# A change to a kernel

A Trainium2 kernel in Tile. Each change is traced through the code before it is run; then its result is given, and at the end why.

## The inputs

From the reference program:

~~~python
kernel_name = 'mk_perceiver_d2_seqx_r4_71cb23'
~~~

The reference program's inputs, by name, type and shape:

~~~text
x: float32 [2, 256, 256]
ctx_512: float32 [2, 4096, 128]
L0_xattn_Wq: float32 [256, 256]
L0_xattn_Wkv: float32 [512, 128]
L0_xattn_Wo: float32 [256, 256]
L0_attn_conv_w: float32 [256, 1, 4]
L0_attn_conv_b: float32 [256]
L0_attn_A: float32 [256, 16]
L0_attn_Bp_w: float32 [16, 256]
L0_attn_Bp_b: float32 [16]
L0_attn_Cp_w: float32 [16, 256]
L0_attn_Cp_b: float32 [16]
L0_attn_D: float32 [256]
L0_attn_gate_w: float32 [256, 256]
L0_attn_gate_b: float32 [256]
L0_attn_out_w: float32 [256, 256]
L0_attn_out_b: float32 [256]
L0_attn_ln_g: float32 [256]
L0_attn_ln_b: float32 [256]
L0_ffn_w_freq_real: float32 [256, 256]
L0_ffn_w_freq_imag: float32 [256, 256]
L0_ffn_bias: float32 [256]
L1_xattn_Wq: float32 [256, 256]
L1_xattn_bq: float32 [256]
L1_xattn_Wk: float32 [128, 256]
L1_xattn_bk: float32 [256]
L1_xattn_Wv: float32 [128, 256]
L1_xattn_bv: float32 [256]
L1_attn_wq: float32 [256, 256]
L1_attn_bq: float32 [256]
L1_attn_wk: float32 [256, 256]
L1_attn_bk: float32 [256]
L1_attn_wv: float32 [256, 256]
L1_attn_bv: float32 [256]
L1_attn_wo: float32 [256, 256]
L1_attn_bo: float32 [256]
L1_ffn_W1: float32 [8, 1024, 256]
L1_ffn_W2: float32 [8, 256, 1024]
L1_ffn_Wr: float32 [8, 256]
~~~

## The kernel

This version passes the check below. Parts that the changes do not touch are left out, as marked.

~~~python
import math
from contextlib import ExitStack
from itertools import chain
import concourse.bass as bass
import concourse.tile as tile
from concourse import mybir
from concourse.masks import make_identity
F32 = mybir.dt.float32
AF = mybir.ActivationFunctionType
ALU = mybir.AluOpType
AX = mybir.AxisListType
P = 128
B, NQ, D = 2, 256, 256
NT = B * NQ // P
NC, CD = 4096, 128
H, DH = 16, 16
NG = 4
VW = DH + 1
NS = 16
E, FF = 8, 1024
NF = FF // P
TOP_Q = min(NQ, max(1, int(math.log(NQ))))
TOP_E = 2
EPS = 1e-5
BOUND = -1.0
LOWEST = -3.0e38
ORDER = "".join(
# ... lines 28 to 40 left out
def perceiver(tc: tile.TileContext, d: dict, out: bass.AP):
    with ExitStack() as ctx:
        again = layers(ctx, tc, d, out, general=False)
    with tc.If(again > 0):
        with ExitStack() as ctx:
            layers(ctx, tc, d, out, general=True)
def layers(ctx: ExitStack, tc: tile.TileContext, d: dict, out: bass.AP, general: bool):
    nc = tc.nc
    pool = lambda name, bufs: tc.tile_pool(name=name, bufs=bufs)
    const = ctx.enter_context(pool("const", 1))
    acts = ctx.enter_context(pool("acts", 1))
    small = ctx.enter_context(pool("small", 4))
    big = ctx.enter_context(pool("big", 1))
    first_banks = ExitStack()
    psum = lambda name, bufs: first_banks.enter_context(
        tc.tile_pool(name=name, bufs=bufs, space=bass.MemoryType.PSUM)
    )
    ps2, ps1, psa = psum("ps2", 3), psum("ps1", 1), psum("psa", 1)
    def bank(name):
        return ps1.tile([P, 512], F32, tag="bank", name=name)
    def large(tag, name):
        return big.tile([P, 4096], F32, tag=tag, name=name)
    def banks(name):
        return ps2.tile([P, 2, 512], F32, tag="banks", name=name)
    ident = const.tile([P, P], F32, tag="ident", name="ident")
    make_identity(nc, ident)
    negm = const.tile([P, 2, 4, 32], F32, tag="negm", name="negm")
    nc.gpsimd.memset(negm, 0.0)
    def load(name, shape, src, eng=None):
        t = const.tile(shape, F32, tag=name, name=name)
        (eng or nc.sync).dma_start(out=t, in_=src)
        return t
    def load_w(name, eng=None):
        src = d[name]
        k, n = src.shape
        return load(name, [P, k // P, n], src.rearrange("(c p) n -> p c n", p=P), eng)
# ... lines 77 to 79 left out
    one0 = const.tile([P, 1], F32, tag="one0", name="one0")
# ... lines 81 to 84 left out
    def load_ctxT(b, c, eng):
        s = slice(c * NC // 4, (c + 1) * NC // 4)
        eng.dma_start(out=ctxT[b][:, s], in_=d["ctxT"][b, :, s])
# ... lines 88 to 92 left out
    cols = const.tile([P, 2, d["cols"].shape[1]], F32, tag="cols", name="cols")
    wo0, bcw, gate_w, out_w, x1_wq, x1_wkT, x1_wv, a1_wq, a1_wk, a1_wv, a1_wo, wr = (
        const.tile([P, d[n].shape[0] // P, d[n].shape[1]], F32, tag=n, name=n)
# ... lines 96 to 100 left out
    bcb = const.tile([P, 2 * NS], F32, tag="l0_bcb", name="l0_bcb")
    nrow = d["rows"].shape[0]
    rows = const.tile([P, nrow, D], F32, tag="rows", name="rows")
    a1_qb = const.tile([P, NG], F32, tag="a1_qb", name="a1_qb")
    a1_kb = const.tile([P, NG], F32, tag="a1_kb", name="a1_kb")
    def late(t, *src):
        def load(behind):
            nc.gpsimd.tensor_copy(t[:, 0, :1] if len(t.shape) == 3 else t[:, :1], behind)
            for o, i in src:
                nc.gpsimd.dma_start(out=o, in_=i)
        return load
    def ctxT1(c):
        o = ctxT[1][:, c * NC // 4 : (c + 1) * NC // 4]
        return late(o, (o, d["ctxT"][1, :, c * NC // 4 : (c + 1) * NC // 4]))
    LATE = [ctxT1(c) for c in range(4)] + [
# ... lines 116 to 133 left out
        def __init__(self, engine):
            self.engine = engine
        def __getattr__(self, name):
            def call(*args, **kw):
                i = getattr(self.engine, name)(*args, **kw)
                return tc.keep_in_program_order(i) if in_order[0] else i
            return call
    te, ve, se = Engine(nc.tensor), Engine(nc.vector), Engine(nc.scalar)
    def rstd_of(mv):
        n = mv.shape[1]
        r = small.tile([P, n], F32, tag="rstd", name="rstd")
        ve.tensor_scalar_add(r, mv[:, :, 1], EPS)
        ve.reciprocal(r, r)
        yield
        se.activation(r, r, AF.Sqrt)
        yield
        return r
    def rstd_by_vector(mv):
        n = mv.shape[1]
        v = small.tile([P, n], F32, tag="rstd", name="var")
        r = small.tile([P, n], F32, tag="rstd", name="rstd")
        t = small.tile([P, n], F32, tag="rstd", name="rt")
        ve.tensor_scalar_add(v, mv[:, :, 1], EPS)
        i32 = mybir.dt.int32
        ve.tensor_scalar(r.bitcast(i32), v.bitcast(i32), -0.5, float(0x5F3759DF), ALU.mult, ALU.add)
        yield
        for _ in range(4):
            ve.scalar_tensor_tensor(t, r, -0.5, r, ALU.mult, ALU.mult)
            ve.tensor_mul(t, t, v)
            ve.scalar_tensor_tensor(r, t, 1.5, r, ALU.add, ALU.mult)
            yield
        return r
    def normalised(src, dst, rstd_of=rstd_of):
        n = src.shape[1]
        st = small.tile([P, n, 6], F32, tag="bnst", name="bnst")
        mv = small.tile([P, n, 2], F32, tag="bnmv", name="bnmv")
# ... lines 170 to 174 left out
        for t in range(n):
            ve.tensor_scalar(
                dst[:, t, :], src[:, t, :], mv[:, t, 0:1], r[:, t : t + 1], ALU.subtract, ALU.mult
            )
            yield
    def turned(src, dst, ps):
        for c in range(2):
            for t in range(2):
                te.transpose(
                    ps[:, c * NQ + t * P : c * NQ + (t + 1) * P], src[:, t, c * P : (c + 1) * P], ident
                )
        yield
        se.copy(dst.rearrange("p c n -> p (c n)"), ps)
        yield
    XN = lambda b: acts.tile([P, 2, D], F32, tag=f"xn{b}", name=f"xn{b}")
    XNT = lambda b: acts.tile([P, 2, NQ], F32, tag=f"xnT{b}", name=f"xnT{b}")
    def of(b):
        return x[:, 2 * b : 2 * b + 2, :]
    def project(ps, w, cs, src):
        for c in range(2):
            te.matmul(ps, lhsT=w[:, c, cs], rhs=src[:, c, :], start=(c == 0), stop=(c == 1))
    def project_rows(ps, src, t, w):
        for c in range(2):
            te.matmul(
                ps, lhsT=src[:, c, t * P : (t + 1) * P], rhs=w[:, c, :], start=(c == 0), stop=(c == 1)
            )
    def lowest_of(m, negm):
        for qt in range(2):
            ve.tensor_scalar_mul(negm[:, qt, :, 0], m(qt), -1.0)
    def lower(q, negm, ps):
        for qt in range(2):
            te.transpose(
                ps[:, qt * P : (qt + 1) * P], negm[:, qt, :, :].rearrange("p j r -> p (j r)"), ident
            )
        yield
        ve.tensor_tensor(q, q, ps[:, :NQ], ALU.add)
        yield
    def add_rows(b, src, w, bank):
        srcT = XNT(b)
        yield from turned(src, srcT, bank("ps_tr"))
        ps = bank("ps_wo")
        for t in range(2):
            project_rows(ps[:, t * D : (t + 1) * D], srcT, t, w)
            yield
        ve.tensor_tensor(of(b), of(b), ps.rearrange("p (t e) -> p t e", t=2), ALU.add)
        yield
    NB = 2 * E - 1
    ALWAYS = E + 4
    DIRECT = 3
    STORED = ALWAYS - 2
    route = ctx.enter_context(pool("route", 1))
    above = route.tile([P, P], F32, tag="above", name="above")
    ones = route.tile([P, P], F32, tag="ones", name="ones")
    first_slot = route.tile([P, E], F32, tag="first_slot", name="first_slot")
    rank = route.tile([P, E], F32, tag="rank", name="rank")
    further = route.tile([P, E - 1], F32, tag="further", name="further")
    dram = ctx.enter_context(tc.tile_pool(name="dram", bufs=1, space=bass.MemoryType.DRAM))
    x_slots = dram.tile([NB * P, D], F32, tag="x_slots", name="x_slots")
    y_slots = dram.tile([STORED * P, D], F32, tag="y_slots", name="y_slots")
# ... lines 234 to 246 left out
    spectral = const.tile([P, 2, D], F32, tag="l0_wk", name="spectral")
    decay = const.tile([P, 2, NS], F32, tag="decay", name="decay")
    sp, U, STATE = {}, {}, {}
    def spectral_loads():
        m = large("K0", "sp").rearrange("p (i c n) -> p i c n", i=8, c=2)
        for i, name in enumerate(("wr", "wi", "cos", "sin", "ncos", "reT", "nimT")):
            sp[name] = m[:, i, :, :]
            if i < 4:
                nc.sync.dma_start(out=sp[name], in_=d["l0_" + name].rearrange("(c p) n -> p c n", p=P))
    def spectral_matrix(bank):
        def product(terms, dst, scale):
            ps = bank("ps_f")
            for i in range(2):
                for n, (l, r) in enumerate(terms):
                    for c in range(2):
                        te.matmul(
                            ps[:, i * D : (i + 1) * D], lhsT=l[:, c, i * P : (i + 1) * P], rhs=r[:, c, :],
                            start=(n == 0 and c == 0), stop=(n == len(terms) - 1 and c == 1),
                        )
                    yield
            se.mul(dst.rearrange("p i n -> p (i n)"), ps, scale)
            yield
# ... lines 269 to 275 left out
    qk_b = const.tile([P, 4], F32, tag="qk_b", name="qk_b")
    def context_maps(bank):
        ps = bank("ps_wqT")
# ... lines 279 to 286 left out
        ps = bank("ps_maps")
# ... lines 288 to 307 left out
    def state_prologue(b, bank):
        yield from add_rows(b, O[b], wo0, bank)
        xn = XN(b)
        yield from normalised(of(b), xn, rstd_of if b else rstd_by_vector)
        xnT = XNT(b)
        yield from turned(xn, xnT, bank("ps_tr"))
        yield
        main = large("P", "states") if b else big.tile([P, 4368], F32, tag="V0", name="states")
# ... lines 316 to 338 left out
        for c in range(2):
            for k in range(1, 4):
                ve.scalar_tensor_tensor(
                    u[:, c, k:], xnT[:, c, : NQ - k], cols[:, c, CONV_W + 3 - k : CONV_W + 4 - k], u[:, c, k:],
                    ALU.mult, ALU.add,
                )
                yield
        if b == 0:
            minus = small.tile([P, 2, 2], F32, tag="minus", name="minus")
# ... lines 348 to 352 left out
            ):
# ... lines 354 to 360 left out
                for c in range(2):
                    ve.scalar_tensor_tensor(o[:, c, :], z[:, c, :], cols[:, c, col : col + 1], e[:, c, :], ALU.add, ALU.mult)
                yield
        else:
# ... lines 365 to 372 left out
        ps = bank("ps_ut")
# ... lines 374 to 389 left out
    def state_loop(b, bank, by_vector):
# ... lines 391 to 393 left out
        IN = {}
        def weighted(n):
            for t in range(2):
                se.mul(a["ub"][n % 2][:, t, :], ut[:, t, :], bcT[:, t, n : n + 1])
        def into(n):
            IN[n] = bank("ps_in")
            for t in range(2):
                for c in range(2):
                    te.transpose(
                        IN[n][:, c * NQ + t * P : c * NQ + (t + 1) * P],
                        a["ub"][n % 2][:, t, c * P : (c + 1) * P], ident,
                    )
        def scan(n):
            for c in range(2):
                ve.tensor_tensor_scan(
                    a["h"][n % 3][:, c, :], decay[:, c, n : n + 1].to_broadcast([P, NQ]),
                    IN[n][:, c * NQ : (c + 1) * NQ], 0.0, ALU.mult, ALU.add,
                )
        def outof(n):
# ... lines 413 to 419 left out
            for t in range(2):
# ... lines 421 to 423 left out
                elif n:
                    ve.scalar_tensor_tensor(yT[:, t, :], o, w, yT[:, t, :], ALU.mult, ALU.add)
                else:
                    ve.tensor_scalar_mul(yT[:, t, :], o, w)
        def summed(n):
            if by_vector < 2:
                te.matmul(yps[:, :D], lhsT=ident, rhs=a["hc"][n % 2], start=(n == 0), stop=(n == NS - 1))
# ... lines 431 to 460 left out
    def state_epilogue(b, bank):
# ... lines 462 to 467 left out
        ps = bank("ps_y0")
# ... lines 469 to 474 left out
        for c in range(2):
            ve.scalar_tensor_tensor(
                y[:, c, :], a["u"][:, c, :], cols[:, c, SKIP : SKIP + 1], ps[:, c * NQ : (c + 1) * NQ],
                ALU.mult, ALU.add,
            )
            yield
        ve.tensor_mul(y, y, a["gT"])
        yield
        st = small.tile([P, 2, 6], F32, tag="bnst", name="bnst")
        mv = small.tile([P, 2, 2], F32, tag="bnmv", name="bnmv")
        ps = bank("ps_z")
# ... lines 486 to 497 left out
        for t in range(2):
            ve.scalar_tensor_tensor(
                zg[:, t, :], zs[t], mv[:, t, 0:1], rows[:, LN_G, :], ALU.subtract, ALU.mult
            )
            ve.scalar_tensor_tensor(
                x[:, 2 * b + t, :], zg[:, t, :], r[:, t : t + 1], x[:, 2 * b + t, :], ALU.mult, ALU.add
            )
            yield
    def spectral_layer(b, bank):
        xn = XN(b)
        yield from normalised(of(b), xn)
        xnT = XNT(b)
# ... lines 510 to 512 left out
        ps = bank("ps_s")
# ... lines 514 to 519 left out
    def context_rows(b):
        nat[b] = large("K0" if b else "Q", f"nat{b}").rearrange("p (k c) -> p k c", c=CD)
        nc.sync.dma_start(out=nat[b], in_=d["ctx"][b].rearrange("(k p) c -> p k c", p=P))
    def context_scores(b, bank):
        xn = XN(b)
        yield from normalised(of(b), xn)
        xnT = XNT(b)
        yield from turned(xn, xnT, bank("ps_tr"))
        qk = XN(b)[:, 0, :]
        ps = bank("ps_qk")
        for c in range(2):
# ... lines 531 to 534 left out
        qb = small.tile([P, 2], F32, tag="qb", name="qb")
        ps = bank("ps_qb")
# ... lines 537 to 546 left out
        rec = small.tile([P, 2], F32, tag="rec", name="rec")
        X1[b] = pr, rec
        exps = []
        def scores(t):
            p = pr[t]
            mp = small.tile([P, NC // 512], F32, tag="mp1", name="mp1")
            for c in range(NC // 512):
# ... lines 554 to 556 left out
                yield
                ve.tensor_scalar(p[:, s], ps, 1.0, None, ALU.mult, ALU.max, accum_out=mp[:, c : c + 1])
                yield
                if c % 2 and exps:
                    exps.pop(0)()
                    yield
            m = small.tile([P, 1], F32, tag="m1", name="m1")
            ve.reduce_max(m, mp, axis=AX.X)
            ve.tensor_add(m, m, qb[:, t : t + 1])
            nb = small.tile([P, 1], F32, tag="nb", name="nb")
            ve.tensor_sub(nb, qb[:, t : t + 1], m)
            parts = small.tile([P, 4], F32, tag="rsp", name="rsp")
# ... lines 569 to 580 left out
        for t in range(2):
            ve.reduce_sum(rec[:, t : t + 1], parts[t], axis=AX.X)
        ve.reciprocal(rec, rec)
        yield
    def context_sums(b, bank):
# ... lines 586 to 588 left out
        waiting = None
        def weigh(k2, pT):
            for c in range(2):
                k = 2 * k2 + c
                te.matmul(
                    av[:, :NQ], lhsT=nat[b][:, k, :], rhs=pT[:, c, :], start=(k == 0), stop=(k == NC // P - 1)
                )
# ... lines 596 to 618 left out
        ps = bank("ps_o1")
# ... lines 620 to 625 left out
        for t in range(2):
            ve.scalar_tensor_tensor(
                x[:, 2 * b + t, :], ps[:, t * D : (t + 1) * D], rec[:, t : t + 1], x[:, 2 * b + t, :],
                ALU.mult, ALU.add,
            )
        yield
    def self_attention(b, bank):
        xn = XN(b)
        yield from normalised(of(b), xn)
        xnT = XNT(b)
        yield from turned(xn, xnT, bank("ps_tr"))
        exps = large("P" if b else "K1", "aexps")
        rest = big.tile([P, 4368], F32, tag="V0" if b else "V1", name="arest")
        QT = [rest[:, g * NQ : (g + 1) * NQ] for g in range(NG)]
        KT = [rest[:, (NG + g) * NQ : (NG + g + 1) * NQ] for g in range(NG)]
        sums = [rest[:, (2 * NG + g) * NQ : (2 * NG + g + 1) * NQ] for g in range(NG)]
        at = 3 * NG * NQ
        nv = H * VW
        vt = rest[:, at : at + 2 * (nv + 16)].rearrange("p (k r) -> p k r", k=2)
        at += 2 * (nv + 16)
# ... lines 646 to 648 left out
        for g in range(NG):
# ... lines 650 to 653 left out
            yield
            ve.tensor_scalar(QT[g], ps[:, :NQ], a1_qb[:, g : g + 1], DH**-0.5, ALU.add, ALU.mult)
            se.activation(KT[g], ps[:, NQ:], AF.Identity, bias=a1_kb[:, g : g + 1])
            yield
        heads = vt[:, :, :nv].rearrange("p k (h r) -> p k h r", r=VW)
        nc.gpsimd.memset(vt[:, :, nv:], 0.0)
        nc.gpsimd.memset(heads[:, :, :, DH], 1.0)
        ps = bank("ps_av")
# ... lines 662 to 672 left out
        def first(g, j0):
            ps = [bank("ps_am") for _ in range(2)]
            def half(qt):
                for jj in range(2):
                    r = slice(32 * (j0 + jj), 32 * (j0 + jj) + 32)
                    te.matmul(
                        ps[jj][:, qt * NQ : (qt + 1) * NQ], lhsT=QT[g][r, qt * P : (qt + 1) * P], rhs=KT[g][r, :],
                        start=True, stop=True,
                    )
            def done():
                for jj in range(2):
                    ve.reduce_max(
                        m[:, :, 4 * g + j0 + jj], ps[jj].rearrange("p (q k) -> p q k", q=2), axis=AX.X
                    )
                    yield
# ... lines 688 to 690 left out
            def half(kc):
                for jj in range(2):
                    r = slice(32 * (j0 + jj), 32 * (j0 + jj) + 32)
                    te.matmul(
                        sc[jj][:, kc * NQ : (kc + 1) * NQ], lhsT=KT[g][r, kc * P : (kc + 1) * P], rhs=QT[g][r, :],
                        start=True, stop=True,
                    )
            def done():
                for jj in range(2):
                    se.activation(p[:, j0 + jj, :], sc[jj], AF.Exp)
                    yield
            return half, done
        def weigh(g, p):
            av = bank("aav")
            for kc in range(2):
                for j in range(4):
                    te.matmul(
                        av[32 * j : 32 * j + 32, :NQ],
                        lhsT=vt[:, kc, (4 * g + j) * VW : (4 * g + j) * VW + 32],
                        rhs=p[:, j, kc * NQ : (kc + 1) * NQ],
                        start=(kc == 0),
# ... lines 712 to 717 left out
        mask = small.tile([P, 2, H], F32, tag="mask", name="mask")
        o_all = acts.tile([P, 2, D], F32, tag=f"O{b}", name="aO")
        tail = small.tile([H, 8], F32, tag="lowest", name="lowest")
        nc.gpsimd.memset(tail, LOWEST)
        def choice():
# ... lines 723 to 730 left out
            top = small.tile([H, 8], F32, tag="top", name="top")
            ve.max(top, mt)
            ve.memset(top[:, TOP_Q:], LOWEST)
            left = rest[:H, : NQ + 8]
# ... lines 735 to 741 left out
            ve.tensor_copy(mask, ps[:, : 2 * H].rearrange("p (q h) -> p q h", q=2))
            yield
        def chosen(g):
            ps = bank("ps_ao")
            for qt in range(2):
                te.transpose(ps[:, qt * P : (qt + 1) * P], sums[g][:, qt * P : (qt + 1) * P], ident)
            yield
            o = ps[:, : 2 * P].rearrange("p (q j r) -> p q j r", q=2, r=32)
            f = small.tile([P, 2, 4], F32, tag="af", name="af")
            ve.reciprocal(f, o[:, :, :, DH])
            ve.tensor_mul(f, f, mask[:, :, 4 * g : 4 * g + 4])
            ve.tensor_tensor(
                o_all[:, :, 4 * DH * g : 4 * DH * (g + 1)].rearrange("p q (j r) -> p q j r", r=DH),
                o[:, :, :, :DH],
                f.unsqueeze(3).to_broadcast([P, 2, 4, DH]),
                ALU.mult,
            )
        choosing = choice()
        for n in range(NG + 3):
            one_pass, other = n < NG, 0 <= n - 2 < NG
            for jm, js in ((2, 0), (0, 2)):
                a = first(n, jm) if one_pass else None
                w = second(n - 2, js, pe(n - 2)) if other else None
                for half in range(2):
                    if a:
                        a[0](half)
                    if w:
                        w[0](half)
                if a or w:
                    yield
                if w:
                    yield from w[1]()
                if a:
                    yield from a[1]()
                if jm == 2 and 0 <= n - 1 < NG:
                    yield from lower(QT[n - 1], neg, bank("ps_negm"))
                for _ in range(2 if n >= NG else 0):
                    yield next(choosing, None)
            if one_pass:
                lowest_of(lambda qt: m[:, qt, 4 * n : 4 * n + 4], neg)
                yield
            if 0 <= n - 3:
                yield from weigh(n - 3, pe(n - 3))
            if n == NG:
                ve.tensor_tensor(of(b), of(b), rows[:, A1_BO, :].unsqueeze(1).to_broadcast([P, 2, D]), ALU.add)
                yield
            if n == NG + 1:
                yield from chosen(0)
                yield
            if n == NG + 2:
                for g in range(1, NG):
                    yield from chosen(g)
                    yield
        for _ in choosing:
            yield
        yield from add_rows(b, o_all, a1_wo, bank)
    head = large("V1", "head")
    xn = head[:, : NT * D].rearrange("p (t e) -> p t e", t=NT)
    xnT = head[:, NT * D : 2 * NT * D].rearrange("p (c n) -> p c n", c=2)
    for _ in normalised(x, xn):
        pass
    for c in range(2):
        ps = bank("ps_tr")
        for t in range(NT):
            nc.tensor.transpose(ps[:, t * P : (t + 1) * P], xn[:, t, c * P : (c + 1) * P], ident)
        if c:
            nc.scalar.copy(xnT[:, c, :], ps)
        else:
            nc.vector.tensor_copy(xnT[:, c, :], ps)
    O = [acts.tile([P, 2, D], F32, tag=f"O{b}", name=f"O{b}") for b in range(B)]
    layer0 = ExitStack()
    one = layer0.enter_context(pool("l0x", 1))
    qk = large("Q", "qk")
    QT = [qk[:, g * NT * P : (g + 1) * NT * P] for g in range(NG)]
    KCS = [qk[:, (NG + i) * 512 : (NG + i + 1) * 512] for i in range(4)]
    def queries(g):
        ps = bank("ps_q")
        for c in range(2):
            te.matmul(ps, lhsT=wq0[:, c, g * P : (g + 1) * P], rhs=xnT[:, c, :], start=(c == 0), stop=(c == 1))
        ve.tensor_scalar_mul(QT[g], ps, DH**-0.5)
    groups = [(b, g) for b in range(B) for g in range(NG)]
    NK = NC // P
    STEPS = NK // 2
    HW = 8 * VW
    chunks = NC // 512
    seen = chunks if general else 1
    VT, KC, AV = {}, {}, {}
    wkc = one.tile([P, H * DH], F32, tag="wkc", name="wkc")
    nc.gpsimd.tensor_copy(
        wkc.rearrange("p (h r) -> p h r", r=DH),
        wk0[:, 0, :].rearrange("p (h r) -> p h r", r=32)[:, :, 1 : 1 + DH],
    )
    KB = [large(f"K{i}", f"KB{i}") for i in range(3)]
    def blank(i, c, copy):
        copy(KB[i][:, c * 1024 : (c + 1) * 1024], one0.to_broadcast([P, 1024]))
    def keys(h2, c):
        b, half = divmod(h2, 2)
        ps = bank("ps_k")
        te.matmul(
            ps, lhsT=wkc[:, half * P : (half + 1) * P], rhs=ctxT[b][:, c * 512 : (c + 1) * 512],
            start=True, stop=True,
        )
        KC[h2, c] = KCS[(h2 * chunks + c) % 4]
        ve.tensor_copy(KC[h2, c], ps)
    def place(G, c):
        kc = KC[G // 2, c]
        for j in range(4):
            at = 64 * (G % 2) + 16 * j
            (nc.scalar if G == 1 else nc.sync).dma_start(
                out=KB[G % 3][32 * j + 1 : 32 * j + 1 + DH, c * 512 : (c + 1) * 512], in_=kc[at : at + DH, :]
            )
    def values_of(h2, k4):
        b, half = divmod(h2, 2)
        if k4 == 0:
            vt = big.tile([P, NK * HW + 16], F32, tag=f"V{half}", name="V")
            nc.gpsimd.memset(vt[:, NK * HW :], 0.0)
            nc.gpsimd.memset(vt[:, : NK * HW].rearrange("p (k r) -> p k r", r=VW)[:, :, DH], 1.0)
            VT[h2] = vt
        ps = bank("ps_v")
        for c in range(4):
            k = (4 * k4 + c) * P
            te.matmul(
                ps[:, c * P : (c + 1) * P],
                lhsT=ctxT[b][:, k : k + P],
                rhs=wv0[:, 0, half * P : (half + 1) * P],
                start=True,
                stop=True,
            )
        ve.tensor_copy(
            VT[h2][:, 4 * k4 * HW : 4 * (k4 + 1) * HW].rearrange("p (k r) -> p k r", r=VW)[:, :, :DH],
            ps.rearrange("p (k r) -> p k r", r=DH),
        )
    def greatest(G):
        b, g = groups[G]
        mp = small.tile([P, 2, 4, seen], F32, tag="mp", name="mp")
        for c in range(seen):
            for qt in range(2):
                two = [banks("ps_1") for _ in range(2)]
                for j in range(4):
                    r = slice(32 * j, 32 * j + 32)
                    te.matmul(
                        two[j // 2][:, j % 2, :],
                        lhsT=QT[g][r, (2 * b + qt) * P : (2 * b + qt + 1) * P],
                        rhs=KB[G % 3][r, c * 512 : (c + 1) * 512],
                        start=True,
                        stop=True,
                    )
                for k in range(2):
                    ve.reduce_max(mp[:, qt, 2 * k : 2 * k + 2, c], two[k], axis=AX.X)
                yield
        m = mp[:, :, :, 0]
        if seen > 1:
            m = small.tile([P, 2, 4], F32, tag="m", name="m")
            ve.reduce_max(m, mp, axis=AX.X)
        lowest_of(lambda qt: m[:, qt, :], negm)
        yield
        for _ in lower(QT[g][:, b * NQ : (b + 1) * NQ], negm, bank("ps_negm")):
            pass
    def scores(n, p):
        G, kp = divmod(n, STEPS)
        b, g = groups[G]
        two = [banks("ps_2") for _ in range(2)]
        for c in range(2):
            k = (2 * kp + c) * P
            for j in range(4):
                r = slice(32 * j, 32 * j + 32)
                te.matmul(
                    two[j // 2][:, j % 2, c * NQ : (c + 1) * NQ],
                    lhsT=KB[G % 3][r, k : k + P],
                    rhs=QT[g][r, b * NQ : (b + 1) * NQ],
                    start=True,
                    stop=True,
                )
        for k in range(2):
            se.activation(p[:, 2 * k : 2 * k + 2, :], two[k], AF.Exp)
    def weigh(n, p):
        G, kp = divmod(n, STEPS)
        b, g = groups[G]
        vt = VT[2 * b + g // 2]
        if kp == 0:
            AV[G] = psa.tile([P, 512], F32, tag="av", name="av")
        for c in range(2):
            for j in range(4):
                at = (2 * kp + c) * HW + (4 * (g % 2) + j) * VW
                te.matmul(
                    AV[G][32 * j : 32 * j + 32, :NQ],
                    lhsT=vt[:, at : at + 32],
                    rhs=p[:, j, c * NQ : (c + 1) * NQ],
                    start=(kp == 0 and c == 0),
                    stop=(kp == STEPS - 1 and c == 1),
                )
        if kp == STEPS - 1:
            av = AV[G]
            AV[G] = XNT(1)[:, 0, :] if G % 2 else one.tile([P, NQ], F32, tag="av", name="av")
            ve.tensor_copy(AV[G], av[:, :NQ])
    def finished(G):
        b, g = groups[G]
        ps = bank("ps_o")
        for qt in range(2):
            te.transpose(ps[:, qt * P : (qt + 1) * P], AV[G][:, qt * P : (qt + 1) * P], ident)
        o = ps[:, : 2 * P].rearrange("p (q j r) -> p q j r", q=2, r=32)
        if not general:
            near = XN(0)[:, 0, : 8 * VW].rearrange("p (q j r) -> p q j r", q=2, r=VW)
            ve.tensor_single_scalar(near, o[:, :, :, :VW], BOUND, ALU.is_le)
            ve.scalar_tensor_tensor(near, o[:, :, :, :VW], -BOUND, near, ALU.is_ge, ALU.mult)
            ve.tensor_reduce(bounded[:, G : G + 1], near, axis=AX.XYZ, op=ALU.min)
        f = small.tile([P, 2, 4], F32, tag="af", name="f")
        ve.reciprocal(f, o[:, :, :, DH])
        ve.tensor_tensor(
            O[b][:, :, 4 * DH * g : 4 * DH * (g + 1)].rearrange("p q (j r) -> p q j r", r=DH),
            o[:, :, :, :DH],
            f.unsqueeze(3).to_broadcast([P, 2, 4, DH]),
            ALU.mult,
        )
    NM = STEPS * len(groups)
    exps = large("P", "exps")
    P_OF = lambda n: exps[:, n % 2 * 2048 : (n % 2 + 1) * 2048].rearrange("p (j n) -> p j n", j=4)
    made = {}
    def at(n, *what):
        made.setdefault(n, []).append(what)
    for h2 in range(B * 2):
        for c in range(chunks):
            n = max(2 * c - 4, -1) if h2 == 0 else 2 * STEPS * h2 - 16 + 2 * c
            if (h2, c) != (0, 0):
                at(n, keys, h2, c)
                at(n, place, 2 * h2, c)
            else:
                at(n, keys, h2, c)
            at(n + (1 if h2 else 4), place, 2 * h2 + 1, c)
        for k4 in range(NK // 4):
            at(2 * k4 - 1 if h2 == 0 else 2 * STEPS * (h2 - 1) + (STEPS + 1 if h2 == 1 else 2) + 2 * k4, values_of, h2, k4)
    for g in range(1, NG):
        at(4 * g - 1, queries, g)
    for c in range(4):
        at(c, blank, 1, c, ve.tensor_copy)
        at(4 + c, blank, 2, c, ve.tensor_copy)
    bounded = const.tile([P, len(groups)], F32, tag="bounded", name="bounded")
    queries(0)
    for c in range(4):
        blank(0, c, nc.scalar.copy)
    ps = bank("ps_k")
    nc.tensor.matmul(ps, lhsT=wk0[:, 0, :P], rhs=ctxT[0][:, :512], start=True, stop=True)
    nc.scalar.activation(KB[0][:, :512], ps, AF.Identity, bias=one0)
    if general:
        for f in LATE:
            f(xn[:, 0, :1])
        route_constants(O[1][:, 0, :])
        for i in (1, 2):
            for c in range(4):
                blank(i, c, ve.tensor_copy)
        for g in range(1, NG):
            queries(g)
        for G in range(len(groups)):
            if G % 2 == 0:
                for c in range(chunks):
                    keys(G // 2, c)
                    for k in range(2):
                        if (G, c, k) != (0, 0, 0):
                            place(G + k, c)
                for k4 in range(NK // 4):
                    values_of(G // 2, k4)
            for _ in greatest(G):
                pass
            for n in range(G * STEPS, (G + 1) * STEPS):
                scores(n, P_OF(n))
                weigh(n, P_OF(n))
            finished(G)
        spectral_loads()
    else:
        for i, f in enumerate(LATE):
            at(20 + i, lambda f=f: f(KCS[0][:, :1]))
        at(50, route_constants, O[1][:, 0, :])
        at(NM - STEPS - 4, spectral_loads)
        in_order[0] = True
        for _ in greatest(0):
            pass
        for f, *what in made[-1]:
            f(*what)
        nxt = None
        for n in range(NM):
            G, i = divmod(n, STEPS)
            scores(n, P_OF(n))
            for f, *what in made.get(n, ()):
                f(*what)
            if n:
                weigh(n - 1, P_OF(n - 1))
            if i == 3 and G:
                finished(G - 1)
            if i == 9 and G + 1 < len(groups):
                nxt = greatest(G + 1)
            if i >= 9 and nxt:
                next(nxt, None)
        weigh(NM - 1, P_OF(NM - 1))
        finished(len(groups) - 1)
        in_order[0] = False
    first_banks.close()
    post = ctx.enter_context(tc.tile_pool(name="post", bufs=8, space=bass.MemoryType.PSUM))
    def bank(name):
        return post.tile([P, 512], F32, tag="s", name=name)
    HOMES = ("ctx0", "ctx1", "Q", "K0", "K2", "K1", "V1")
    weights = []
    def experts(e):
        w = large(HOMES[len(weights) % len(HOMES)], "w")
        w1 = w[:, : 2 * FF].rearrange("p (c f) -> p c f", c=2)
        w2 = w[:, 2 * FF :].rearrange("p (c o) -> p c o", c=NF)
        if isinstance(e, int):
            s1, s2 = d["moe_w1"][e], d["moe_w2"][e]
        else:
            s1 = d["moe_w1"][bass.ds(e, 1)].rearrange("o k f -> (o k) f")
            s2 = d["moe_w2"][bass.ds(e, 1)].rearrange("o k f -> (o k) f")
        nc.sync.dma_start(out=w1, in_=s1.rearrange("(c p) f -> p c f", p=P))
        nc.sync.dma_start(out=w2, in_=s2.rearrange("(c p) o -> p c o", p=P))
        weights.append((w1, w2))
    LOADED = len(HOMES)
    xn5 = const.tile([P, NT, D], F32, tag="l0_wq", name="xn5")
    count = const.tile([P, P], F32, tag="l0_wv", name="count")
    nc.gpsimd.iota(count, pattern=[[1, P]], base=1, channel_multiplier=0, allow_small_or_imprecise_dtypes=True)
    logits = const.tile([P, NT, E], F32, tag="logits", name="logits")
    def router(b, bank):
        yield from normalised(of(b), xn5[:, 2 * b : 2 * b + 2, :])
        xnT = XNT(b)
        yield from turned(xn5[:, 2 * b : 2 * b + 2, :], xnT, bank("ps_tr"))
        ps = bank("ps_r")
        for t in range(2):
            project_rows(ps[:, t * E : (t + 1) * E], xnT, t, wr)
        yield
        ve.tensor_copy(logits[:, 2 * b : 2 * b + 2, :], ps[:, : 2 * E].rearrange("p (t e) -> p t e", e=E))
        yield
    def later(*what):
        for f, *at in what:
            f(*at)
        yield
    streams = {
        "a": chain(
            state_prologue(1, bank), state_loop(1, bank, 1), state_epilogue(1, bank),
            spectral_layer(1, bank), later((context_rows, 1)), context_scores(1, bank),
            context_sums(1, bank), self_attention(1, bank), router(1, bank),
        ),
        "b": chain(
            state_prologue(0, bank), state_loop(0, bank, 2), state_epilogue(0, bank), spectral_layer(0, bank),
            later((context_rows, 0)), context_scores(0, bank), context_sums(0, bank),
            self_attention(0, bank), router(0, bank),
        ),
        "m": spectral_matrix(bank),
    }
    in_order[0] = True
    for which in "" if general else ORDER:
        next(streams[which], None)
    for which in "mba":
        for _ in streams[which]:
            pass
    for stream in streams.values():
        assert next(stream, stream) is stream
    layer0.close()
    for e in range(LOADED):
        experts(e)
    in_order[0] = False
    with pool("ffn", 1) as one:
        gathered = large("P", "gathered")
        room = big.tile([P, 4368], F32, tag="V0", name="room")
        warm = small.tile([P, 1], F32, tag="warm", name="warm")
        nc.scalar.activation(warm, xn5[:, NT - 1, :1], AF.Exp, scale=0.0)
        picked = one.tile([P, NT + 1, E], F32, tag="picked", name="picked")
        nc.vector.memset(picked[:, NT, :], 0.0)
        def at_work(n):
            ps = bank("ps_work")
            for _ in range(n):
                te.matmul(ps[:, :D], lhsT=ident, rhs=rows[:, LN_G, :], start=True, stop=True)
        over_t = lambda t: t.unsqueeze(1).to_broadcast([P, NT, E])
        over_e = lambda t: t.unsqueeze(2).to_broadcast([P, NT, E])
        lg = logits
        best = one.tile([P, TOP_E, NT], F32, tag="best", name="best")
        sel = one.tile([P, TOP_E, NT, E], F32, tag="sel", name="sel")
        rest = one.tile([P, NT, E], F32, tag="rest", name="rest")
        f = one.tile([P, NT], F32, tag="fr", name="fr")
        for i in range(TOP_E):
            of_these = rest if i else lg
            nc.vector.reduce_max(best[:, i, :], of_these, axis=AX.X)
            nc.vector.tensor_tensor(sel[:, i, :, :], of_these, over_e(best[:, i, :]), ALU.is_equal)
            nc.vector.tensor_tensor(sel[:, i, :, :], sel[:, i, :, :], over_t(rank), ALU.mult)
            nc.vector.reduce_max(f, sel[:, i, :, :], axis=AX.X)
            nc.vector.tensor_tensor(sel[:, i, :, :], over_t(rank), over_e(f), ALU.is_equal)
            if i + 1 < TOP_E:
                nc.vector.scalar_tensor_tensor(rest, sel[:, i, :, :], LOWEST, lg, ALU.mult, ALU.add)
        nc.vector.tensor_add(picked[:, :NT, :], sel[:, 0, :, :], sel[:, 1, :, :])
        in_order[0] = True
        at_work(4)
        ps = bank("ps_n")
        te.matmul(
            ps[:, : (NT + 1) * E], lhsT=above, rhs=picked.rearrange("p t e -> p (t e)"), start=True, stop=False
        )
        for t in range(NT):
            te.matmul(
                ps[:, (t + 1) * E : (NT + 1) * E].rearrange("p (t e) -> p t e", e=E), lhsT=ones,
                rhs=picked[:, t : t + 1, :].to_broadcast([P, NT - t, E]), start=False, stop=(t == NT - 1),
            )
        at_work(4)
        pos = ps[:, : NT * E].rearrange("p (t e) -> p t e", e=E)
        num = ps[:, NT * E : (NT + 1) * E]
        xs, xT, hT = {}, {}, {}
        def turn_to(k, ps):
            xT[k] = room[:, 2816 + k % 3 * D : 2816 + (k % 3 + 1) * D].rearrange("p (c n) -> p c n", c=2)
            nc.vector.tensor_copy(xT[k], ps[:, : 2 * P].rearrange("p (c n) -> p c n", c=2))
        number = one.tile([P, NT, E], F32, tag="number", name="number")
        nc.vector.scalar_tensor_tensor(number, pos, 1.0, picked[:, :NT, :], ALU.add, ALU.mult)
        def direct(k):
            S = gathered[:, 2048 + k * 512 : 2048 + (k + 1) * 512].rearrange("p (t n) -> p t n", t=NT)
            for t in range(NT):
                nc.vector.tensor_single_scalar(S[:, t, :], count, number[:, t, k : k + 1], ALU.is_equal)
            ps = bank("ps_xs")
            for c in range(2):
                for t in range(NT):
                    te.matmul(
                        ps[:, c * P : (c + 1) * P], lhsT=xn5[:, t, c * P : (c + 1) * P], rhs=S[:, t, :],
                        start=(t == 0), stop=(t == NT - 1),
                    )
            turn_to(k, ps)
        direct(0)
        in_order[0] = False
        more = one.tile([P, E], F32, tag="more", name="more")
# ... lines 1162 to 1164 left out
        upto = one.tile([P, E], F32, tag="upto", name="upto")
        nc.vector.tensor_tensor_scan(upto, ones[:, :E], more, 0.0, ALU.mult, ALU.add)
        away = one.tile([P, E], F32, tag="away", name="away")
        nc.vector.tensor_sub(away, upto, more)
        nc.vector.tensor_scalar(away, away, float(P), float((E - 1) * P), ALU.mult, ALU.add)
        nc.vector.tensor_sub(away, away, first_slot)
        slot = one.tile([P, NT, E], F32, tag="slot", name="slot")
        nc.vector.scalar_tensor_tensor(slot, pos, float(P), over_t(away), ALU.is_ge, ALU.mult)
        nc.vector.tensor_add(slot, slot, pos)
        nc.vector.tensor_add(slot, slot, over_t(first_slot))
        two = one.tile([P, TOP_E, NT, E], F32, tag="two", name="two")
        nc.vector.tensor_tensor(two, sel, slot.unsqueeze(1).to_broadcast([P, TOP_E, NT, E]), ALU.mult)
        both = one.tile([P, TOP_E, NT], F32, tag="both", name="both")
        nc.vector.reduce_sum(both, two, axis=AX.X)
        at = one.tile([P, TOP_E, NT], mybir.dt.int32, tag="at", name="at")
        nc.vector.tensor_copy(at, both)
        scattered = []
        for t in range(NT):
            for i in range(TOP_E):
                w = nc.gpsimd.indirect_dma_start(
                    out=x_slots, out_offset=bass.IndirectOffsetOnAxis(ap=at[:, i, t : t + 1], axis=0),
                    in_=xn5[:, t, :], in_offset=None,
                )
                for other in scattered:
                    tc.declare_no_dep(w.ins, other.ins, reason="no two tokens and choices share a slot")
                scattered.append(w)
        for k in range(1, DIRECT):
            direct(k)
        before = one.tile([P, E - 1, E], F32, tag="before", name="before")
        nc.vector.tensor_tensor(
            before,
            upto.unsqueeze(1).to_broadcast([P, E - 1, E]),
            further.unsqueeze(2).to_broadcast([P, E - 1, E]),
            ALU.is_le,
        )
        who = one.tile([P, E - 1], F32, tag="who", name="who")
        nc.vector.reduce_sum(who, before, axis=AX.X)
        unbounded = const.tile([P, 1], mybir.dt.int32, tag="unbounded", name="unbounded")
        def again():
            return nc.values_load(unbounded[0:1, :], min_val=0, max_val=P + E)
        if not general:
            few = small.tile([P, 2], F32, tag="few", name="few")
            nc.vector.tensor_reduce(few[:, :1], bounded, axis=AX.X, op=ALU.min)
            ps = bank("ps_few")
            nc.tensor.matmul(ps[:, :1], lhsT=ones, rhs=few[:, :1], start=True, stop=True)
            nc.vector.tensor_scalar(few[:, :1], ps[:, :1], -1.0, float(P), ALU.mult, ALU.add)
            nc.vector.tensor_scalar(few[:, 1:], upto[:, E - 1 :], float(ALWAYS - E), 0.0, ALU.subtract, ALU.max)
            nc.vector.tensor_tensor(unbounded, few[:, :1], few[:, 1:], ALU.add)
        whoi = one.tile([P, E - 1], mybir.dt.int32, tag="whoi", name="whoi")
        nc.vector.tensor_scalar_min(whoi, who, float(E - 1))
        mx = best[:, 0, :]
        pe = one.tile([P, NT, E], F32, tag="pe", name="pe")
        nc.vector.tensor_tensor(pe, lg, mx.unsqueeze(2).to_broadcast([P, NT, E]), ALU.subtract)
        nc.scalar.activation(pe, pe, AF.Exp)
        share = one.tile([P, TOP_E, NT], F32, tag="share", name="share")
# ... lines 1220 to 1222 left out
        sm = small.tile([P, NT], F32, tag="rsm", name="rsm")
        nc.vector.reduce_sum(sm, pe, axis=AX.X)
        nc.vector.reciprocal(sm, sm)
        nc.vector.tensor_mul(share, share, sm.unsqueeze(1).to_broadcast([P, TOP_E, NT]))
        rs = small.tile([P, NT], F32, tag="rs2", name="rs2")
# ... lines 1228 to 1230 left out
        known = one.tile([P, TOP_E, NT], mybir.dt.int32, tag="known", name="known")
        nc.vector.tensor_scalar_min(known, both, float(STORED * P - 1))
        kept = one.tile([P, TOP_E, NT], F32, tag="kept", name="kept")
        nc.vector.scalar_tensor_tensor(kept, both, float(STORED * P), share, ALU.is_lt, ALU.mult)
        def fetch(k):
            xs[k] = room[:, 2048 + k % 3 * D : 2048 + (k % 3 + 1) * D]
            nc.scalar.dma_start(out=xs[k], in_=x_slots[k * P : (k + 1) * P, :])
        def turn(k):
            ps = bank("ps_xs")
            for c in range(2):
                nc.tensor.transpose(ps[:, c * P : (c + 1) * P], xs[k][:, c * P : (c + 1) * P], ident)
            turn_to(k, ps)
# ... lines 1243 to 1256 left out
        Y, SHARES = {}, {}
# ... lines 1258 to 1270 left out
        def shares(k):
            m = [gathered[:, 2048 + i * 512 : 2048 + (i + 1) * 512].rearrange("p (t n) -> p t n", t=NT) for i in range(2)]
            rel = small.tile([P, TOP_E, NT], F32, tag="rel", name="rel")
            nc.vector.tensor_scalar_add(rel, both, float(1 - k * P))
            for i in range(TOP_E):
                for t in range(NT):
                    nc.vector.tensor_scalar(
                        m[i][:, t, :], count, rel[:, i, t : t + 1], share[:, i, t : t + 1], ALU.is_equal, ALU.mult
                    )
            nc.vector.tensor_tensor(m[0], m[0], m[1], ALU.add)
# ... lines 1281 to 1285 left out
        def combine(ks):
            ps = [bank("ps_c") for _ in range(NT)]
            for k in ks:
                for t in range(NT):
                    nc.tensor.matmul(
                        ps[t][:, :D], lhsT=SHARES[k][:, t * P : (t + 1) * P], rhs=Y[k],
                        start=(k == ks[0]), stop=(k == ks[-1]),
                    )
            for t in range(NT):
                ve.tensor_tensor(x[:, t, :], x[:, t, :], ps[t][:, :D], ALU.add)
        def collect(i, t):
            row = gathered[:, (i * NT + t) * D : (i * NT + t + 1) * D]
            nc.gpsimd.indirect_dma_start(
                out=row, out_offset=None, in_=y_slots,
                in_offset=bass.IndirectOffsetOnAxis(ap=known[:, i, t : t + 1], axis=0),
            )
            def added():
                ve.scalar_tensor_tensor(x[:, t, :], row, kept[:, i, t : t + 1], x[:, t, :], ALU.mult, ALU.add)
            return added
        def expert_of(k):
            return nc.values_load(
                whoi[0:1, k - E : k - E + 1], engines=[mybir.EngineType.SP], min_val=0, max_val=E - 1
            )
        def blocks(k0, k1, behind):
            for k in range(max(k0, DIRECT), min(k0 + 4, k1)):
                fetch(k)
            for k in range(max(k0, DIRECT), k0 + 2):
                turn(k)
            hidden(k0)
# ... lines 1315 to 1323 left out
        def next_weights(k):
            e = k + LOADED
            if e < ALWAYS:
                experts(e if e < E else expert_of(e))
            if k == STORED - 3:
                shares(STORED)
                shares(STORED + 1)
            if k == STORED - 1:
                rows_of.extend(collect(i, t) for i in range(TOP_E) for t in range(NT))
        def write():
            for t in range(NT):
                (nc.scalar if t % 2 else nc.sync).dma_start(out=out[t * P : (t + 1) * P, :], in_=x[:, t, :])
# ... lines 1336 to 1348 left out
        def add_up(k):
            shares(k)
            combine((k,))
        blocks(ALWAYS, NB, add_up)
        write()
def _laid_out(i):
    import numpy as np
    f = np.float32
    T = lambda a: np.ascontiguousarray(np.asarray(a).T)
    def quadrants(wT):
        w = np.asarray(wT).reshape(-1, H, DH)
        o = np.zeros((w.shape[0], H, 32), f)
        o[:, :, 1 : 1 + DH] = w
        return o.reshape(w.shape[0], H * 32)
    def quadrant_columns(v, first):
        o = np.zeros((NG, 4, 32), f)
        o[:, :, 0] = first
        o[:, :, 1 : 1 + DH] = np.asarray(v).reshape(NG, 4, DH)
        return np.ascontiguousarray(o.reshape(NG, P).T)
# ... lines 1368 to 1373 left out
    return {
# ... lines 1375 to 1382 left out
        "cols": np.concatenate(
# ... lines 1384 to 1389 left out
            ],
            axis=1,
        ),
        "l0_bcw": np.concatenate([T(i["L0_attn_Bp_w"]), T(i["L0_attn_Cp_w"])], axis=1),
        "l0_bcb": np.concatenate([i["L0_attn_Bp_b"], i["L0_attn_Cp_b"]]).reshape(2 * NS, 1),
        "l0_gate_w": T(i["L0_attn_gate_w"]),
# ... lines 1396 to 1422 left out
def kernel(**inputs):
# ... lines 1424 to 1428 left out
    for name, a in _laid_out(inputs).items():
        a = np.ascontiguousarray(a)
        arrays[f"in_{name}"] = a
        aps[name] = nc.dram_tensor(f"in_{name}", a.shape, mybir.dt.from_np(a.dtype), kind="ExternalInput").ap()
    out = nc.dram_tensor("out_x", (B * NQ, D), F32, kind="ExternalOutput").ap()
# ... lines 1434 to 1438 left out
~~~

## The check

Each version is built for the chip and then run in the instruction-level simulator with its race detector on. The run must end, and the outputs must be finite and agree with the reference within bounds. A version can fail by a data race, a semaphore race, a deadlock, NaN or inf, wrong values, a read of memory that it has not written, or a refusal by the build. The simulator fills memory that was never written with NaN and refuses most reads of bytes that still belong to an earlier tile. Tile gives a tile its slot at its first write; tiles of one tag take their slots in the order in which the code first writes them, while other ready work may be reordered; a deadlock over slots is found when the kernel is built.

## Change 1, to the kernel above

~~~diff
--- before.py
+++ after.py
@@ -939,12 +939,13 @@
         ps = bank("ps_o")
         for qt in range(2):
             te.transpose(ps[:, qt * P : (qt + 1) * P], AV[G][:, qt * P : (qt + 1) * P], ident)
-        o = ps[:, : 2 * P].rearrange("p (q j r) -> p q j r", q=2, r=32)
+        o = ps[:, : 2 * P].rearrange("p (q j r) -> p q j r", q=2, r=32)[:, :, :, :VW]
         if not general:
-            near = XN(0)[:, 0, : 8 * VW].rearrange("p (q j r) -> p q j r", q=2, r=VW)
-            ve.tensor_single_scalar(near, o[:, :, :, :VW], BOUND, ALU.is_le)
-            ve.scalar_tensor_tensor(near, o[:, :, :, :VW], -BOUND, near, ALU.is_ge, ALU.mult)
-            ve.tensor_reduce(bounded[:, G : G + 1], near, axis=AX.XYZ, op=ALU.min)
+            whole, o = o, XN(0)[:, 0, : 8 * VW].rearrange("p (q j r) -> p q j r", q=2, r=VW)
+            ve.tensor_scalar(o, whole, BOUND, -BOUND, ALU.min, ALU.max)
+            same = XN(0)[:, 1, : 8 * VW].rearrange("p (q j r) -> p q j r", q=2, r=VW)
+            ve.tensor_tensor(same, o, whole, ALU.is_equal)
+            ve.tensor_reduce(bounded[:, G : G + 1], same, axis=AX.XYZ, op=ALU.min)
         f = small.tile([P, 2, 4], F32, tag="af", name="f")
         ve.reciprocal(f, o[:, :, :, DH])
         ve.tensor_tensor(
~~~

### Trace

1. The diff has one hunk, in `finished(G)`.
   - `o` is now cut to `:VW`, giving a PSUM view [128, 2, 4, 17] of `ps_o`.
   - With `general=False`, `whole` takes that view and `o` becomes an SBUF view of plane 0 of an `XN(0)` tile (pool `acts`, tag `xn0`).
   - A `tensor_scalar` writes `o` from `whole` (min, then max).
   - `same` is plane 1 of another `XN(0)` expression, and `tensor_tensor` writes it from `o` and `whole`.
   - `tensor_reduce` reads `same` into column G of `bounded`.
   - The unchanged `reciprocal` and final `tensor_tensor` now read `o` from SBUF instead of PSUM.

2. Shapes. `ps[:, : 2 * P]` is 256 columns = 2·4·32, and cutting the last axis to 17 gives [128, 2, 4, 17]. `8 * VW` = 136 of 256 columns, rearranged to q=2, j=4, r=17. These agree. `o[:, :, :, DH]` is index 16 of 17, and `o[:, :, :, :DH]` is 16 wide. The general branch only reads fewer columns of the same view. No shape fails.

3. Operands. Does the comparison take two PSUM inputs? In `ve.tensor_tensor(same, o, whole, ALU.is_equal)`, `o` is in SBUF and only `whole` is in PSUM. The Trainium skill's page on PSUM allows a VectorE instruction one tensor input from PSUM, so this is legal. In `whole, o = o, XN(0)...` the right side is evaluated first, so `whole` is the old view. The Python is sound.

4. Values. `BOUND = -1.0`, so the clamp is max(min(v, -1), 1) = 1.0 for every v. `same` is 1 only where the sum is exactly 1.0. In the old code (v <= -1)·(v >= 1) was 0 everywhere, so `unbounded` was at least 128 and the second pass ran under `tc.If(again > 0)`. In the new code a column of `bounded` stays 0 unless all 136 sums on a partition equal 1.0, which real sums do not do. The reciprocal of 1.0 is finite. So the first pass would hold placeholder values and the second pass, with `general=True`, would rewrite `out`. The arithmetic gives no NaN.

5. Slots. Do the two `XN(0)` expressions name one tile? The definition is `XN = lambda b: acts.tile([P, 2, D], F32, tag=f"xn{b}", name=f"xn{b}")`. Every call runs `acts.tile`, so each makes a new tile. The pool is `acts = ctx.enter_context(pool("acts", 1))`, one slot per tag. Plane 0 of the first call and plane 1 of the second are therefore planes of two different tiles, T1 and T2, both tagged `xn0`, competing for a single slot.

6. First trip, G = 0 (called from the loop at n = 19, i = 3, G = 1).
   - `ve.tensor_scalar(o, whole, ...)` is T1's first write; T1 takes the only `xn0` slot.
   - `ve.tensor_tensor(same, o, whole, ALU.is_equal)` is T2's first write; it needs the `xn0` slot, so T1 must first be released.
   - T1's release waits for all its accessors. One is this same instruction, which reads `o`. Two more come later: `ve.reciprocal(f, o[:, :, :, DH])` and the multiply into `O[b]`.
   
   The instruction thus waits for a release that waits for the instruction itself. A cycle stands already at G = 0.

7. Could reordering break the cycle? The read of `o` and the write of `same` are in one instruction, so no order completes the read before T2's allocation. In addition `in_order[0] = True` is set around this loop, so the later readers follow in program order. G = 4 and G = 7 have the same pattern but are never reached.

8. Did the earlier code avoid this? It called `XN(0)` once per `finished`, and `near` was dead after `tensor_reduce`, so the next G's tile could take the slot. In `context_scores` the printed `qk = XN(b)[:, 0, :]` follows `turned(xn, xnT, ...)`, which reads `xn` before the new tile is printed as made; the lines writing `qk` are left out. Only the new code has one tile of the tag read by the instruction that first writes another.

9. Remaining places. `same` is fully written before `tensor_reduce` reads it, and `ps_o` has its last reader earlier than before, which only frees the bank sooner. Nothing there precedes the slot cycle, and the wrong first-pass values in step 4 never come to run.

10. Weighing. The self-wait on tag `xn0` is certain on every schedule, is met while the program is being scheduled, and comes before any numerical result. The forecast is that the build will find a deadlock over the single `xn0` slot at the `is_equal` instruction.

Verdict before the run: it deadlocks (chance of passing: 3 in 100).

### Result

The version deadlocked.

~~~text
DeadlockException: Deadlock detected!
Tile V_1283 (needed by I-1284, InstMemset from kernel.py::857) is waiting for a slot of tag 'V0' of pool 'big' (bufs=1); all of that tag's slots are held by V_223.
Tile count_3693 (needed by I-3694, InstIota from kernel.py::1059) is waiting for a slot of tag 'l0_wv' of pool 'const' (bufs=1); all of that tag's slots are held by l0_wv_99.
Tile sp_3254 (needed by I-3255, InstDMACopy from kernel.py::255) is waiting for a slot of tag 'K0' of pool 'big' (bufs=1); all of that tag's slots are held by KB0_174.
Tile w_5721 (needed by I-5722, InstDMACopy from kernel.py::1053) is waiting for a slot of tag 'ctx0' of pool 'big' (bufs=1); all of that tag's slots are held by ctxT0_95.
Tile nat0_4481 (needed by I-4482, InstDMACopy from kernel.py::522) is waiting for a slot of tag 'Q' of pool 'big' (bufs=1); all of that tag's slots are held by qk_171.
Tile V_2171 (needed by I-2172, InstMemset from kernel.py::857) is waiting for a slot of tag 'V1' of pool 'big' (bufs=1); all of that tag's slots are held by V_749.
Tile w_5724 (needed by I-5725, InstDMACopy from kernel.py::1053) is waiting for a slot of tag 'ctx1' of pool 'big' (bufs=1); all of that tag's slots are held by ctxT1_96.
Tile xn0_829 (needed by I-830, InstTensorTensor from kernel.py::138) is waiting for a slot of tag 'xn0' (without tag= or offset=, a tile's tag is its name) of pool 'acts' (bufs=1); all of that tag's slots are held by xn0_827.
Tile ps_k_847 (needed by I-848, InstMatmult from kernel.py::138) is waiting for a slot of tag 'bank' of pool 'ps1' (bufs=1); all of that tag's slots are held by ps_o_824.
If the tiles on a line above must be live at the same time, raise bufs= for their tag or give some of them another tag.
  line 1435, in kernel: with tile.TileContext(nc) as tc:
~~~

## Trying a fix

Step 6 found it: tile `xn0_829`, first written by I-830, an InstTensorTensor, waits for the one slot of tag `xn0`, held by `xn0_827`, which that instruction reads as `o`. A repair must put both planes in one tile; the other lines follow from the stalled queue.

~~~diff
--- before.py
+++ after.py
@@ -942,7 +942,8 @@
         o = ps[:, : 2 * P].rearrange("p (q j r) -> p q j r", q=2, r=32)[:, :, :, :VW]
         if not general:
-            whole, o = o, XN(0)[:, 0, : 8 * VW].rearrange("p (q j r) -> p q j r", q=2, r=VW)
+            planes = XN(0)
+            whole, o = o, planes[:, 0, : 8 * VW].rearrange("p (q j r) -> p q j r", q=2, r=VW)
             ve.tensor_scalar(o, whole, BOUND, -BOUND, ALU.min, ALU.max)
-            same = XN(0)[:, 1, : 8 * VW].rearrange("p (q j r) -> p q j r", q=2, r=VW)
+            same = planes[:, 1, : 8 * VW].rearrange("p (q j r) -> p q j r", q=2, r=VW)
             ve.tensor_tensor(same, o, whole, ALU.is_equal)
             ve.tensor_reduce(bounded[:, G : G + 1], same, axis=AX.XYZ, op=ALU.min)
~~~

Each `finished(G)` now makes one `xn0` tile, whose last reader is the multiply into `O[b]`; the next call can then take the slot. No space is added, and the two planes are disjoint. The new risk is that the first pass carries clamped sums of 1.0 through later layers, so its routing may differ. Those values stay finite, and the second pass should still rewrite `out`, so a pass is likely. Chance of passing: 88 in 100.

The patched version passed the check.

The run confirms that one `XN(0)` tile with two disjoint planes lets the build finish and the outputs agree; the patched version was not run on a chip. The patch cures the fault: clamp and comparison stay, and no part of the change is given up. The pass does not show the first pass's own values or routing, since the second pass rewrites `out`. No other printed place needs the same mend. The try is too strict where it says that a repair must put both planes in one tile: the message also offers a larger `bufs=` or another tag. Also, `finished` makes the tile only with `general=False`. The lines by which the first pass returns `again` are left out, so that the second pass runs and rewrites `out` is inferred from `with tc.If(again > 0):` and the last `write()`.

## Why change 1 failed

The deciding rule, stated with the check, is that a tile gets its slot at its first write; with one slot, the earlier tile of the tag must have had its last use by then. Before the change, `finished` made one `XN(0)` tile, and `near` was dead after `tensor_reduce`, so the next call could take the slot.

On a chip. The build stops while the instructions are being ordered, so no program exists and nothing reaches a chip.

The trace in hindsight. The forecast was right, and steps 5 and 6, which decide it, hold. Step 2 is false where it says that the general branch reads fewer columns: its view is narrower, but the `reciprocal` and the multiply read the same columns as before. Recounted: 8·17 = 136 columns; 32 / 2 = 16 steps per group, so n = 19 gives G = 1, i = 3 and calls `finished(0)`. Step 8's comparison with `context_scores` rests partly on left-out lines. Step 9's bank is not freed sooner in this build: the last reader of `ps_o` is the stalled `is_equal` instruction itself, which is why `ps_k_847` waits for `ps_o_824` in the message. Step 4's 128 needs only that `ones`, whose write is left out, holds finite values: the minimum in `few` is 0 on every partition, so the matmul gives 0 and the next line adds `float(P)`. The pass of the patched version, which keeps the same clamp, settles that the clamp's values do not break the check.

To carry over. When a change takes a second view through a helper that calls `pool.tile`, check whether it makes another tile of a tag whose slots are all held, and whether the instruction that first writes the new tile, or one that must follow it, still uses the tile whose slot it waits for.
